# A change to a kernel

A Trainium2 kernel in raw Bass for eight cores. Each change is traced through the code before it is run; then its result is given, and at the end why.

## The inputs

The reference program's inputs, by name, type and shape, before any split over the cores:

~~~text
r_num_features: float32 [2048, 13]
r_cat_features: int32 [2048, 26]
L0_rec_W_num: float32 [13, 64]
L0_rec_b_num: float32 [13, 64]
L0_rec_cat_tables: float32 [26, 1250, 64]
L0_rec_W_Q: float32 [3, 64, 64]
L0_rec_W_K: float32 [3, 64, 64]
L0_rec_W_V: float32 [3, 64, 64]
L0_rec_W_O: float32 [3, 64, 64]
L0_rec_W_Res: float32 [3, 64, 64]
L0_rec_W_final: float32 [1, 2496]
L0_rec_b_final: float32 [1]
~~~

## The kernel

This version passes the check below. Parts that the changes do not touch are left out, as marked.

~~~python
from contextlib import ExitStack
# ... lines 2 to 8 stand in the diff
ACT = mybir.ActivationFunctionType
AX = mybir.AxisListType.X
B, NUM_NUM, NUM_CAT, VOCAB = 2048, 13, 26, 1250
E, L, H = 64, 3, 2
F = NUM_NUM + NUM_CAT
D = E // H
SCALE = float(D) ** -0.5
P = 128
CORES = 8
PER_CORE = B // CORES
J = 3
T = 2
G = 2
TOK = J * F
QROWS = T * F
GROUP = T * J
GROUPS = -(-PER_CORE // GROUP)
CHUNKS = -(-GROUPS // G)
NT = G * T
COLS = CHUNKS * NT
CAT_ROWS = J * NUM_CAT
NUM_ROWS = J * NUM_NUM
PARTS = -(-GROUPS * J // P)
ROWS = -(-GROUPS * J // PARTS)
AHEAD, PAST = 3, 4
STEPS = range(-AHEAD, CHUNKS + PAST)
def groups_in(c):
    return min(G, GROUPS - c * G)
def recsys_attention(nc, num, cat, tables, w_key, w_val, wres_t, w_fin, b_fin, out):
    with ExitStack() as ctx:
        def sb(name, shape, dt=F32):
            return ctx.enter_context(nc.sbuf_tensor(name, shape, dt))
        def bank(name):
            return ctx.enter_context(nc.psum_tensor(name, [P, 512], F32))
        def sem(name):
            return ctx.enter_context(nc.semaphore(name))
        def each_layer(name, layers=L):
            return [sem(f"{name}{n}") for n in range(layers)]
        key_in = sb("key_in", [E, L, T + 1, E])
        wk_sb, wq_sb = key_in[:, :, 0:T, :], key_in[:, :, T, :]
        val_in = sb("val_in", [E, L, T + 1, E])
        wv_sb, wo_sb = val_in[:, :, 0:T, :], val_in[:, :, T, :]
        key_w = sb("key_w", [P, L, H, T, E])
        val_w = sb("val_w", [P, L - 1, T, H, E])
        res_w = sb("res_w", [P, L - 1, T, E])
        fin_in = sb("fin_in", [E, F + T * E])
        fin_w, wres_sb = fin_in[:, 0:F], fin_in[:, F:]
# ... lines 56 to 65 stand in the diff
        halves = sb("halves", [P, T])
        cat_sb = sb("cat_sb", [CAT_ROWS, COLS + 1], I32)
        cat_all = sb("cat_all", [CAT_ROWS, COLS + 1])
        cat_f, base_f = cat_all[:, 0:COLS], cat_all[:, COLS:]
        neg_f = sb("neg_f", [CAT_ROWS, COLS])
        row_sb = sb("row_sb", [CAT_ROWS, COLS], U32)
        num_in = sb("num_in", [G * NUM_ROWS, CHUNKS * T + 2 * E])
        num_sb, num_w, num_b = num_in[:, 0:CHUNKS * T], num_in[:, CHUNKS * T:CHUNKS * T + E], num_in[:, CHUNKS * T + E:]
# ... lines 74 to 83 stand in the diff
        top = [sb(f"top{n}", [QROWS, G, J, H]) for n in range(L)]
        den = [sb(f"den{n}", [QROWS, G, H, J]) for n in range(L)]
        inv = [sb(f"inv{n}", [QROWS, G, H, J]) for n in range(L)]
        mix = [sb(f"mix{n}", [TOK, G * H, J, T, F]) for n in range(L - 1)]
        worth = sb("worth", [QROWS, H, G, J, F])
        gain = sb("gain", [QROWS, H, G, J, F])
        skip = sb("skip", [P, G, J, F])
        num_h = sb("num_h", [QROWS, H, G, J])
        part_h = sb("part_h", [QROWS, H, G, J])
        partial = sb("partial", [QROWS, CHUNKS * G, J])
        partial_skip = sb("partial_skip", [P, CHUNKS * G, J])
        z, size, ez, y = [sb(name, [ROWS, PARTS * T]) for name in ("z", "size", "ez", "y")]
        ps_key, ps_s, ps_t = bank("ps_key"), bank("ps_s"), bank("ps_t")
        ps_val, ps_worth = bank("ps_val"), bank("ps_worth")
        ps_y = [bank(f"ps_y{n}") for n in range(L - 1)]
        ps_x = bank("ps_x")
        kq_loaded = sem("kq_loaded")
        vo_loaded = sem("vo_loaded")
        res_loaded = sem("res_loaded")
        num_loaded = sem("num_loaded")
        fin_loaded = sem("fin_loaded")
        cat_loaded = sem("cat_loaded")
        res_zeroed = sem("res_zeroed")
        blank = sem("blank")
        masks_made = sem("masks_made")
        key_prod = sem("key_prod")
        val_prod = sem("val_prod")
        out_prod = sem("out_prod")
        mixed_kept = sem("mixed_kept")
# ... lines 113 to 128 stand in the diff
        val_ready = each_layer("val_ready")
        s_done = each_layer("s_done")
        top_ready = each_layer("top_ready")
        sub_ready = each_layer("sub_ready")
        exp_ready = each_layer("exp_ready")
        den_ready = each_layer("den_ready")
        inv_ready = each_layer("inv_ready")
        p_ready = each_layer("p_ready", L - 1)
        t_done = each_layer("t_done", L - 1)
        mix_ready = each_layer("mix_ready", L - 1)
        y_done = each_layer("y_done", L - 1)
        gain_ready = sem("gain_ready")
        skip_ready = sem("skip_ready")
        skip_summed = sem("skip_summed")
        num_done = sem("num_done")
        part_done = sem("part_done")
        fin_done = sem("fin_done")
        z_done = sem("z_done")
        e_done = sem("e_done")
        y_step = sem("y_step")
        written = sem("written")
# ... lines 150 to 160 stand in the diff
                sp.dma_start(cat_sb[:], cat).then_inc(cat_loaded, 16)
                sp.dma_start(val_in[:], w_val).then_inc(vo_loaded, 16)
                sp.dma_start(fin_in[:], w_fin).then_inc(fin_loaded, 16)
                sp.wait_ge(res_zeroed, 1)
                for t in range(T):
                    sp.dma_start(res_w[E * t:E * (t + 1), :, t, :], wres_t.rearrange("l i o -> i l o")).then_inc(res_loaded, 16)
                sp.wait_ge(y_step, 6)
                sp.dma_start(out, y[:]).then_inc(written, 16)
                sp.wait_ge(written, 16)
            @block.gpsimd
            def _(pool):
                def gather(c, ns):
                    for n in ns:
                        if n < groups_in(c) * T:
# ... lines 175 to 178 left out
                def multiply_numbers(c):
                    if c:
                        pool.wait_ge(num_ready, c)
                    nc.gpsimd.tensor_tensor(
                        tok_mul[:], num_w.unsqueeze(1).to_broadcast([G * NUM_ROWS, T, E]),
                        num_sb[:, c * T:(c + 1) * T].unsqueeze(2).to_broadcast([G * NUM_ROWS, T, E]),
                        ALU.mult).then_inc(mul_done, 1)
                def add_bias(c):
                    pool.wait_ge(mul_done, c + 1)
                    if c >= 2:
                        pool.wait_ge(x_turned, c - 1)
# ... lines 190 to 201 stand in the diff
                    pool.wait_ge(exp_ready[last_l], c + 1)
                    if c:
                        pool.wait_ge(num_done, c)
                    ng = groups_in(c)
                    nc.gpsimd.tensor_tensor(gain[:, :, 0:ng].rearrange("p h g j k -> p h g (j k)"),
                                            probs[last_l][:, 0:ng].rearrange("p g h j k -> p h g (j k)"),
                                            worth[:, :, 0:ng].rearrange("p h g j k -> p h g (j k)"), ALU.mult).then_inc(gain_ready, 1)
                nc.gpsimd.memset(res_w[:], 0.0).then_inc(res_zeroed, 1)
                nc.gpsimd.memset(ident[:], 0.0)
                nc.gpsimd.memset(same[:], 1.0).then_inc(blank, 1)
                pool.wait_ge(blank, 1)
                nc.gpsimd.affine_select(out=ident[:], in_=ident[:], compare_op=ALU.not_equal, fill=1.0, base=0,
                                        pattern=[[-1, P]], channel_multiplier=1)
                nc.gpsimd.affine_select(out=same[:], in_=same[:], compare_op=ALU.is_ge, fill=0.0, base=0,
                                        pattern=[[-F, J]], channel_multiplier=1).then_inc(blank, 1)
# ... lines 217 to 224 stand in the diff
                pool.wait_ge(num_loaded, 16)
                multiply_numbers(0)
                add_bias(0)
                gather(1, range(NT // 2))
                for i in STEPS:
                    ahead3, ahead2, ahead1, this, past1, past2, past3, past4 = chunks_at(i)
                    if ahead3:
                        if ahead3 >= 2:
                            pool.wait_ge(x_turned, ahead3 - 1)
                        gather(ahead3, range(NT // 2, NT))
# ... lines 235 to 239 left out
                    if ahead3 is not None and ahead3 >= 2:
                        pool.wait_ge(x_turned, ahead3 - 1)
                        gather(ahead3, range(NT // 2))
                    if past2 is not None:
                        multiply_worth(past2)
                for k in range(2):
                    pool.wait_ge(gathered[k], 16 * T * sum(groups_in(c) for c in range(k, CHUNKS, 2)))
            @block.tensor
            def _(pe):
                def turn(c):
                    ng = groups_in(c)
# ... lines 251 to 286 stand in the diff
                        for h in range(H):
                            k = (g * H + h) * P
                            last = nc.tensor.transpose(ps_t[0:TOK, k:k + QROWS], probs[n][:, g, h, :, :].rearrange("p j k -> p (j k)"),
                                                       ident[0:QROWS, 0:QROWS])
                    last.then_inc(t_done[n], 1)
                def score(n, c):
                    for g in range(groups_in(c)):
                        for j in range(J):
                            k = (g * J + j) * H * F
                            last = nc.tensor.matmul(ps_s[0:QROWS, k:k + H * F], x_diag[n][:, g, j, :, :].rearrange("p t q -> p (t q)"),
                                                    keys[n][:, g, j, :, :].rearrange("p h k -> p (h k)"),
                                                    start=True, stop=True, skip_group_check=True)
# ... lines 299 to 305 stand in the diff
                            for t in range(T):
                                last = nc.tensor.matmul(ps_y[n][E * t:E * (t + 1), g * TOK:(g + 1) * TOK], vals[n][:, g, t, h, :],
                                                        mix[n][:, g * H + h, :, t, :],
                                                        start=False, stop=(h == H - 1), skip_group_check=True)
                    last.then_inc(y_done[n], 1)
                def wait(s, count):
                    if count > 0:
                        pe.wait_ge(s, count)
                pe.wait_ge(kq_loaded, 16)
                for h, ps in enumerate((ps_key, ps_t)):
                    rows = slice(D * h, D * (h + 1))
                    for n in range(L):
                        last = nc.tensor.matmul(ps[:, n * E:(n + 1) * E], wk_sb[rows, n, :, :].rearrange("o t i -> o (t i)"),
                                                wq_sb[rows, n, :], start=True, stop=True, skip_group_check=True)
                    last.then_inc(key_prod, 1)
                pe.wait_ge(vo_loaded, 16)
                for h, ps in enumerate((ps_val, ps_worth)):
                    rows = slice(D * h, D * (h + 1))
                    for n in range(L - 1):
                        nc.tensor.matmul(ps[:, n * E:(n + 1) * E], wv_sb[rows, n, :, :].rearrange("o t i -> o (t i)"),
                                         wo_sb[rows, n, :], start=True, stop=True, skip_group_check=True)
                    nc.tensor.matmul(ps[0:E, (L - 1) * E:L * E], wo_sb[rows, L - 1, :], wv_sb[rows, L - 1, 0, :],
                                     start=True, stop=True, skip_group_check=True).then_inc(val_prod, 1)
                pe.wait_ge(masks_made, 1)
                turn(0)
                pe.wait_ge(fin_loaded, 16 * 2)
                pe.wait_ge(mixed_kept, 1)
                for h in range(H):
                    nc.tensor.matmul(ps_s[:, h * F:(h + 1) * F], mixed_w[:, h, :, :].rearrange("e t i -> e (t i)"), fin_w,
# ... lines 335 to 341 stand in the diff
                    if past2 is not None:
                        wait(*turned_taken)
                        pe.wait_ge(p_ready[1], past2 + 1)
# ... lines 345 to 366 stand in the diff
                    if past2 is not None:
                        pe.wait_ge(val_ready[1], past2 + 1)
# ... lines 369 to 388 stand in the diff
                        wait(*turned_taken)
                        pe.wait_ge(p_ready[0], this + 1)
                        turn_probs(0, this)
                        turned_taken = (mix_ready[0], this + 1)
                    if past1 is not None:
# ... lines 394 to 411 stand in the diff
                        pe.wait_ge(val_ready[0], this + 1)
# ... lines 413 to 460 stand in the diff
                    copy(keys[n][:, 0:ng].rearrange("p g j h k -> p h (g j) k"),
                         ps_key[:, 0:H * G * TOK].rearrange("p (h n k) -> p h n k", h=H, k=F)[:, :, 0:ng * J]).then_inc(key_ready[n], 1)
                def take_values(n, c):
                    ng = groups_in(c)
                    act.wait_ge(val_done[n], c + 1)
                    copy(vals[n][:, 0:ng].rearrange("p g t h e -> p (g t h e)"), ps_val[0:TOK, 0:ng * T * H * E]).then_inc(val_ready[n], 1)
                def take_worth(c):
                    ng = groups_in(c)
                    act.wait_ge(val_done[last_l], c + 1)
                    if c:
                        act.wait_ge(gain_ready, c)
                    copy(worth[:, :, 0:ng].rearrange("p h g j k -> p h (g j k)"),
                         ps_worth[0:QROWS, 0:H * G * TOK].rearrange("p (h x) -> p h x", h=H)[:, :, 0:ng * TOK]).then_inc(val_ready[last_l], 1)
                def spread(n, c, js=range(J)):
                    k = groups_in(c) * H
                    act.wait_ge(t_done[n], c + 1)
                    for j in js:
                        last = nc.scalar.activation(mix[n][:, 0:k, j, :, :].rearrange("p n t q -> p n (t q)"), mix_t[:, 0:k, 0:QROWS],
                                                    ACT.Copy, scale=same[0:TOK, j:j + 1])
                    if j == J - 1:
                        last.then_inc(mix_ready[n], 1)
                def exponentials(n, c):
                    ng = groups_in(c)
                    act.wait_ge(sub_ready[n], c + 1)
                    nc.scalar.activation(probs[n][:, 0:ng], probs[n][:, 0:ng], ACT.Exp, scale=SCALE).then_inc(exp_ready[n], 1)
# ... lines 486 to 502 stand in the diff
                        take_keys(0, this)
# ... lines 504 to 530 stand in the diff
                        spread(0, this, (0,))
                    if past1 is not None:
                        exponentials(1, past1)
# ... lines 534 to 540 stand in the diff
            def _(dve):
                def sums(n, c):
                    ng = groups_in(c)
                    dve.wait_ge(exp_ready[n], c + 1)
                    nc.vector.tensor_reduce(den[n][:, 0:ng], probs[n][:, 0:ng], AX, ALU.add).then_inc(den_ready[n], 1)
                def invert(n, c):
                    ng = groups_in(c)
                    dve.wait_ge(den_ready[n], c + 1)
                    nc.vector.reciprocal(inv[n][:, 0:ng], den[n][:, 0:ng]).then_inc(inv_ready[n], 1)
                def probabilities(n, c):
                    k = groups_in(c) * H * J
                    dve.wait_ge(inv_ready[n], c + 1)
                    whole = probs[n][:].rearrange("p g h j k -> p (g h j) k")[:, 0:k]
                    nc.vector.tensor_tensor(whole, whole,
                                            inv[n][:].rearrange("p g h j -> p (g h j)")[:, 0:k].unsqueeze(2).to_broadcast([QROWS, k, F]),
                                            ALU.mult).then_inc(p_ready[n], 1)
                def maxima(n, c):
                    dve.wait_ge(s_done[n], c + 1)
                    for g in range(groups_in(c)):
                        nc.vector.tensor_reduce(top[n][:, g].rearrange("p j h -> p (j h)"),
                                                ps_s[0:QROWS, g * J * H * F:(g + 1) * J * H * F].rearrange("p (r k) -> p r k", k=F),
                                                AX, ALU.max).then_inc(top_ready[n], 1)
                def subtract(n, c):
                    for g in range(groups_in(c)):
                        dve.wait_ge(top_ready[n], c * G + (g + 1))
                        last = nc.vector.tensor_tensor(
                            probs[n][:, g].rearrange("p h j k -> p j h k"),
# ... lines 568 to 582 stand in the diff
                    nc.vector.tensor_reduce(partial_skip[:, c * G:c * G + ng, :].rearrange("p g j -> p (g j)"),
                                            skip[:, 0:ng].rearrange("p g j f -> p (g j) f"), AX, ALU.add).then_inc(skip_summed, 1)
                def head_logits(c):
                    ng = groups_in(c)
                    dve.wait_ge(gain_ready, c + 1)
                    nc.vector.tensor_reduce(num_h[:, :, 0:ng], gain[:, :, 0:ng], AX, ALU.add).then_inc(num_done, 1)
                def head_means(c):
                    ng = groups_in(c)
                    dve.wait_ge(inv_ready[last_l], c + 1)
                    dve.wait_ge(num_done, c + 1)
                    nc.vector.tensor_tensor(part_h[:, :, 0:ng], num_h[:, :, 0:ng], inv[last_l][:, 0:ng].rearrange("p g h j -> p h g j"),
                                            ALU.mult).then_inc(part_done, 1)
                def add_heads(c):
                    ng = groups_in(c)
# ... lines 597 to 604 stand in the diff
                nc.vector.tensor_scalar(neg_f[:], cat_f, 0.0, float(VOCAB), ALU.is_lt, ALU.mult).then_inc(idx_step, 1)
                dve.wait_ge(idx_step, 2)
                nc.vector.tensor_tensor(neg_f[:], cat_f, neg_f[:], ALU.add).then_inc(idx_step, 1)
                dve.wait_ge(idx_step, 3)
# ... lines 609 to 616 stand in the diff
                    dve.wait_ge(key_prod, h + 1)
                    for t in range(T):
                        half = slice(E * t, E * (t + 1))
                        last = nc.vector.tensor_copy(key_w[half, :, h, t, :], ps[half, 0:L * E].rearrange("p (n x) -> p n x", n=L))
                    last.then_inc(key_kept, 1)
                for h, ps in enumerate((ps_val, ps_worth)):
                    dve.wait_ge(val_prod, h + 1)
                    for t in range(T):
                        half = slice(E * t, E * (t + 1))
                        last = nc.vector.tensor_copy(val_w[half, :, t, h, :], ps[half, 0:(L - 1) * E].rearrange("p (n x) -> p n x", n=L - 1))
                    last.then_inc(val_kept, 1)
# ... lines 628 to 646 stand in the diff
                        head_logits(past4)
                    if past2 is not None:
                        sums(1, past2)
                        invert(1, past2)
                        probabilities(1, past2)
                    if past3 is not None:
# ... lines 653 to 659 stand in the diff
                    if past3 is not None:
                        skip_logits(past3)
                    if this is not None:
                        maxima(0, this)
                        subtract(0, this)
                    if past4 is not None:
                        add_heads(past4)
                    if past3 is not None:
                        sums(2, past3)
                    if this is not None:
# ... lines 670 to 683 stand in the diff
                dve.wait_ge(y_step, 1)
                nc.vector.scalar_tensor_tensor(out=size[:], in0=z[:], scalar=-1.0, in1=z[:], op0=ALU.mult, op1=ALU.max).then_inc(y_step, 1)
                dve.wait_ge(e_done, 1)
                nc.vector.tensor_scalar(y[:], ez[:], 1.0, None, ALU.add).then_inc(y_step, 1)
                nc.vector.scalar_tensor_tensor(out=z[:], in0=z[:], scalar=0.0, in1=ez[:], op0=ALU.is_ge,
                                               op1=ALU.max).then_inc(y_step, 1)
                dve.wait_ge(y_step, 3)
                nc.vector.reciprocal(size[:], y[:]).then_inc(y_step, 1)
                dve.wait_ge(y_step, 5)
                nc.vector.tensor_tensor(y[:], z[:], size[:], ALU.mult).then_inc(y_step, 1)
def kernel(**inputs):
# ... lines 695 to 701 left out
    def by_number(x):
        return np.ascontiguousarray(x[order].reshape(CHUNKS, G, T, J, NUM_NUM).transpose(1, 4, 3, 0, 2).reshape(G * NUM_ROWS, CHUNKS * T))
    fin = a["W_final"].reshape(F, E)
    shared = {
# ... lines 706 to 708 left out
        "wres_t": a["W_Res"][:L - 1].transpose(0, 2, 1),
        "w_fin": np.concatenate([fin[NUM_NUM:].T, fin[:NUM_NUM].T] + [a["W_Res"][L - 1]] * T, axis=1),
        "b_fin": np.repeat(a["b_final"][None], ROWS, axis=0),
# ... lines 712 to 715 left out
    num_weights = np.concatenate([num_weights] * G)
    cores = []
    for c in range(CORES):
        mine = slice(c * PER_CORE, (c + 1) * PER_CORE)
# ... lines 720 to 722 left out
    args = [nc.dram_tensor(f"in_{name}", x.shape, mybir.dt.from_np(x.dtype), kind="ExternalInput").ap() for name, x in cores[0].items()]
    args.append(nc.dram_tensor("out_y", (ROWS, PARTS * T), F32, kind="ExternalOutput").ap())
    recsys_attention(nc, *args)
    r = run(nc, [{f"in_{k}": v for k, v in x.items()} for x in cores], core_ids=list(range(CORES)))
    def in_order(y):
        rows = np.asarray(y).reshape(ROWS, PARTS, T).transpose(1, 0, 2).reshape(-1, T)[:GROUPS * J]
        return rows.reshape(GROUPS, J, T).transpose(0, 2, 1).reshape(-1)[:PER_CORE]
    return np.ascontiguousarray(np.concatenate([in_order(x["out_y"]) for x in r.results]))
~~~

## The check

Each version is built for the chip and then run in the instruction-level simulator with its race detector on. The run must end, and the outputs must be finite and agree with the reference within bounds. A version can fail by a data race, a semaphore race, a deadlock, NaN or inf, wrong values, a read of memory that it has not written, or a refusal by the build. The simulator fills memory that was never written with NaN and refuses most reads of bytes that still belong to an earlier tile.

## Change 1, to the kernel above

~~~diff
--- before.py
+++ after.py
@@ -2,7 +2,6 @@
 import concourse.bass as bass
 from concourse import mybir
 F32 = mybir.dt.float32
-F32R = mybir.dt.float32r
 I32 = mybir.dt.int32
 U32 = mybir.dt.uint32
 ALU = mybir.AluOpType
@@ -56,10 +55,6 @@
         mixed_w = sb("mixed_w", [E, H, T, E])
         out_w = sb("out_w", [P, H, T, F])
         skip_w = sb("skip_w", [P, F])
-        key_parts = [sb(f"key_{part}", [P, L, H, T, E], F32R) for part in ("hi", "lo")]
-        val_parts = [sb(f"val_{part}", [P, L - 1, T, H, E], F32R) for part in ("hi", "lo")]
-        res_parts = [sb(f"res_{part}", [P, L - 1, T, E], F32R) for part in ("hi", "lo")]
-        out_parts = [sb(f"out_{part}", [P, H, T, F], F32R) for part in ("hi", "lo")]
         fin_b = sb("fin_b", [ROWS, 1])
         ident = sb("ident", [P, P])
         same = sb("same", [P, J])
@@ -74,10 +69,8 @@
         tok_cat = sb("tok_cat", [CAT_ROWS, CHUNKS, G, T, E])
         tok_num = sb("tok_num", [G * NUM_ROWS, 2, T, E])
         tok_mul = sb("tok_mul", [G * NUM_ROWS, T, E])
-        x_hi = [sb(f"x_hi{n}", [P, G, TOK], F32R) for n in range(L)]
-        x_lo = [sb(f"x_lo{n}", [P, G, TOK], F32R) for n in range(L)]
+        x = [sb(f"x{n}", [P, G, J, F]) for n in range(L)]
         x_diag = [sb(f"x_diag{n}", [P, G, J, T, F]) for n in range(L)]
-        x_end = sb("x_end", [P, G, J, F])
         keys = [sb(f"keys{n}", [P, G, J, H, F]) for n in range(L)]
         vals = [sb(f"vals{n}", [TOK, G, T, H, E]) for n in range(L - 1)]
         probs = [sb(f"probs{n}", [QROWS, G, H, J, F]) for n in range(L)]
@@ -113,16 +106,14 @@
         key_kept = sem("key_kept")
         val_kept = sem("val_kept")
         out_kept = sem("out_kept")
-        hi_made = sem("hi_made")
-        parts_made = sem("parts_made")
         idx_step = sem("idx_step")
         mul_done = sem("mul_done")
         num_ready = sem("num_ready")
         gathered = [sem(f"gathered{k}") for k in range(2)]
         x_turned = sem("x_turned")
-        hi_ready = each_layer("hi_ready")
-        lo_ready = each_layer("lo_ready")
-        diag_ready = each_layer("diag_ready")
+        x_ready = each_layer("x_ready")
+        upper_ready = each_layer("upper_ready")
+        lower_ready = each_layer("lower_ready")
         key_done = each_layer("key_done")
         key_ready = each_layer("key_ready")
         val_done = each_layer("val_done")
@@ -150,11 +141,15 @@
         tab_rows = tables.rearrange("c v e -> (c v) e")
         mix_t = ps_t[0:TOK, :].rearrange("p (n q) -> p n q", q=P)
         last_l = L - 1
-        KEYS_MADE, VALS_MADE, RES_MADE, OUT_MADE = 1, 2, 3, 4
         def chunks_at(i):
             return [i - lag if 0 <= i - lag < CHUNKS else None for lag in range(-AHEAD, PAST + 1)]
-        def even(ng):
-            return ng * TOK + ng * TOK % 2
+        half_rows = [slice(E * t, E * (t + 1)) for t in range(T)]
+        def new_tokens(n, ng, rows):
+            if n:
+                return ps_y[n - 1][rows, 0:ng * TOK].rearrange("p (g j f) -> p g j f", g=ng, j=J)
+            return ps_x[rows, 0:ng * TOK].rearrange("p (g f j) -> p g j f", g=ng, j=J)
+        def flat_tokens(n, ng):
+            return x[n][:, 0:ng].rearrange("p g j f -> p (g j f)")
         with nc.Block() as block:
             @block.sync
             def _(sp):
@@ -190,12 +185,12 @@
                     nc.gpsimd.tensor_tensor(tok_num[:, c % 2], tok_mul[:],
                                             num_b.unsqueeze(1).to_broadcast([G * NUM_ROWS, T, E]), ALU.add).then_inc(num_ready, 1)
                 def multiply_skip(c):
-                    pool.wait_ge(diag_ready[last_l], c + 1)
+                    pool.wait_ge(x_ready[last_l], c + 1)
                     if c:
                         pool.wait_ge(skip_summed, c)
                     ng = groups_in(c)
                     nc.gpsimd.tensor_tensor(skip[:, 0:ng].rearrange("p g j f -> p (g j) f"),
-                                            x_end[:, 0:ng].rearrange("p g j f -> p (g j) f"),
+                                            x[last_l][:, 0:ng].rearrange("p g j f -> p (g j) f"),
                                             skip_w[:].unsqueeze(1).to_broadcast([P, ng * J, F]), ALU.mult).then_inc(skip_ready, 1)
                 def multiply_worth(c):
                     pool.wait_ge(val_ready[last_l], c + 1)
@@ -217,8 +212,8 @@
                 pool.wait_ge(blank, 2)
                 nc.gpsimd.affine_select(out=same[:], in_=same[:], compare_op=ALU.is_ge, fill=0.0, base=F - 1,
                                         pattern=[[F, J]], channel_multiplier=-1)
-                for x in x_diag:
-                    last = nc.gpsimd.memset(x[:], 0.0)
+                for diag in x_diag:
+                    last = nc.gpsimd.memset(diag[:], 0.0)
                 last.then_inc(masks_made, 1)
                 pool.wait_ge(idx_step, 5)
                 gather(0, range(NT))
@@ -251,36 +246,30 @@
                     pe.wait_ge(gathered[c % 2], 16 * T * (c // 2 * G + ng))
                     pe.wait_ge(num_ready, c + 1)
                     if c:
-                        pe.wait_ge(diag_ready[0], c)
+                        pe.wait_ge(upper_ready[0], c)
+                        pe.wait_ge(lower_ready[0], c)
                     for g in range(ng):
                         nc.tensor.transpose(ps_x[:, g * TOK:g * TOK + CAT_ROWS],
                                             tok_cat[:, c, g, :, :].rearrange("p t e -> p (t e)"), ident[0:CAT_ROWS, 0:CAT_ROWS])
                     rows = ng * NUM_ROWS
                     nc.tensor.transpose(ps_x[:, 0:G * TOK].rearrange("p (g x) -> p g x", g=G)[:, 0:ng, CAT_ROWS:TOK],
                                         tok_num[0:rows, c % 2].rearrange("p t e -> p (t e)"), ident[0:rows, 0:rows]).then_inc(x_turned, 1)
-                def by_parts(out, w_parts, x_parts, stop=True):
-                    for k, (w, x) in enumerate(((0, 0), (0, 1), (1, 0))):
-                        last = nc.tensor.matmul(out, w_parts[w], x_parts[x], start=(k == 0), stop=(stop and k == 2), skip_group_check=True)
-                    return last
-                def flat(parts, *at):
-                    names = "abcd"[:len(parts[0].shape) - 1 - len(at)]
-                    return [x[(slice(None), *at)].rearrange(f"p {' '.join(names)} -> p ({' '.join(names)})") for x in parts]
-                def x_parts(n, ng):
-                    return [x[:].rearrange("p g x -> p (g x)")[:, 0:even(ng)] for x in (x_hi[n], x_lo[n])]
                 def project_keys(n, c):
                     ng = groups_in(c)
                     for h in range(H):
-                        last = by_parts(ps_key[:, h * G * TOK:h * G * TOK + even(ng)], flat(key_parts, n, h), x_parts(n, ng))
+                        last = nc.tensor.matmul(ps_key[:, h * G * TOK:h * G * TOK + ng * TOK], key_w[:, n, h, :, :].rearrange("p t e -> p (t e)"),
+                                                flat_tokens(n, ng), start=True, stop=True, skip_group_check=True)
                     last.then_inc(key_done[n], 1)
                 def project_values(n, c):
                     for g in range(groups_in(c)):
-                        last = by_parts(ps_val[0:TOK, g * T * H * E:(g + 1) * T * H * E], (x_hi[n][:, g, :], x_lo[n][:, g, :]),
-                                        flat(val_parts, n))
+                        last = nc.tensor.matmul(ps_val[0:TOK, g * T * H * E:(g + 1) * T * H * E], x[n][:, g, :, :].rearrange("p j f -> p (j f)"),
+                                                val_w[:, n, :, :, :].rearrange("p t h e -> p (t h e)"), start=True, stop=True, skip_group_check=True)
                     last.then_inc(val_done[n], 1)
                 def project_worth(c):
                     ng = groups_in(c)
                     for h in range(H):
-                        last = by_parts(ps_worth[0:QROWS, h * G * TOK:h * G * TOK + even(ng)], flat(out_parts, h), x_parts(last_l, ng))
+                        last = nc.tensor.matmul(ps_worth[0:QROWS, h * G * TOK:h * G * TOK + ng * TOK], out_w[:, h, :, :].rearrange("p t f -> p (t f)"),
+                                                flat_tokens(last_l, ng), start=True, stop=True, skip_group_check=True)
                     last.then_inc(val_done[last_l], 1)
                 def turn_probs(n, c):
                     for g in range(groups_in(c)):
@@ -299,7 +288,8 @@
                     last.then_inc(s_done[n], 1)
                 def skip_into(n, c):
                     ng = groups_in(c)
-                    by_parts(ps_y[n][:, 0:even(ng)], flat(res_parts, n), x_parts(n, ng), stop=False)
+                    nc.tensor.matmul(ps_y[n][:, 0:ng * TOK], res_w[:, n, :, :].rearrange("p t e -> p (t e)"), flat_tokens(n, ng),
+                                     start=True, stop=False, skip_group_check=True)
                 def mix_values(n, c):
                     for g in range(groups_in(c)):
                         for h in range(H):
@@ -335,7 +325,8 @@
                                      start=True, stop=True, skip_group_check=True)
                 nc.tensor.matmul(ps_s[:, H * F:(H + 1) * F], wres_sb, fin_w,
                                  start=True, stop=True, skip_group_check=True).then_inc(out_prod, 1)
-                keys_taken = values_taken = turned_taken = (None, 0)
+                turned_taken = keys_taken = (key_kept, H)
+                values_taken = (mixed_kept, 1)
                 scores_taken = (out_kept, 1)
                 for i in STEPS:
                     ahead3, ahead2, ahead1, this, past1, past2, past3, past4 = chunks_at(i)
@@ -345,22 +336,21 @@
                         turn_probs(1, past2)
                         turned_taken = (mix_ready[1], past2 + 1)
                     if past3 is not None:
-                        pe.wait_ge(parts_made, OUT_MADE)
                         wait(val_ready[last_l], past3)
                         project_worth(past3)
                     if this is not None:
-                        pe.wait_ge(diag_ready[0], this + 1)
+                        pe.wait_ge(upper_ready[0], this + 1)
+                        pe.wait_ge(lower_ready[0], this + 1)
                         pe.wait_ge(key_ready[0], this + 1)
                         wait(*scores_taken)
                         score(0, this)
                         scores_taken = (sub_ready[0], this + 1)
                     if past1 is not None:
                         wait(*keys_taken)
-                        pe.wait_ge(lo_ready[1], past1 + 1)
+                        pe.wait_ge(x_ready[1], past1 + 1)
                         project_keys(1, past1)
                         keys_taken = (key_ready[1], past1 + 1)
                     if this is not None:
-                        pe.wait_ge(parts_made, VALS_MADE)
                         wait(*values_taken)
                         project_values(0, this)
                         values_taken = (val_ready[0], this + 1)
@@ -369,20 +359,22 @@
                         pe.wait_ge(mix_ready[1], past2 + 1)
                         mix_values(1, past2)
                     if this is not None:
-                        pe.wait_ge(parts_made, RES_MADE)
-                        wait(diag_ready[1], this)
+                        pe.wait_ge(res_loaded, 16 * T)
+                        wait(upper_ready[1], this)
+                        wait(lower_ready[1], this)
                         skip_into(0, this)
                     if ahead1:
                         turn(ahead1)
                     if past1 is not None:
-                        pe.wait_ge(diag_ready[1], past1 + 1)
+                        pe.wait_ge(upper_ready[1], past1 + 1)
+                        pe.wait_ge(lower_ready[1], past1 + 1)
                         pe.wait_ge(key_ready[1], past1 + 1)
                         wait(*scores_taken)
                         score(1, past1)
                         scores_taken = (sub_ready[1], past1 + 1)
                     if past2 is not None:
                         wait(*keys_taken)
-                        pe.wait_ge(lo_ready[2], past2 + 1)
+                        pe.wait_ge(x_ready[2], past2 + 1)
                         project_keys(2, past2)
                         keys_taken = (key_ready[2], past2 + 1)
                     if this is not None:
@@ -394,18 +386,19 @@
                         wait(*values_taken)
                         project_values(1, past1)
                         values_taken = (val_ready[1], past1 + 1)
-                        wait(diag_ready[2], past1)
+                        wait(upper_ready[2], past1)
+                        wait(lower_ready[2], past1)
                         skip_into(1, past1)
                     if past2 is not None:
-                        pe.wait_ge(diag_ready[2], past2 + 1)
+                        pe.wait_ge(upper_ready[2], past2 + 1)
+                        pe.wait_ge(lower_ready[2], past2 + 1)
                         pe.wait_ge(key_ready[2], past2 + 1)
                         wait(*scores_taken)
                         score(2, past2)
                         scores_taken = (sub_ready[2], past2 + 1)
                     if ahead1 is not None:
-                        pe.wait_ge(parts_made, KEYS_MADE)
                         wait(*keys_taken)
-                        pe.wait_ge(lo_ready[0], ahead1 + 1)
+                        pe.wait_ge(x_ready[0], ahead1 + 1)
                         project_keys(0, ahead1)
                         keys_taken = (key_ready[0], ahead1 + 1)
                     if this is not None:
@@ -413,48 +406,27 @@
                         pe.wait_ge(mix_ready[0], this + 1)
                         mix_values(0, this)
                 pe.wait_ge(fin_done, CHUNKS)
-                pe.wait_ge(diag_ready[0], CHUNKS)
+                pe.wait_ge(upper_ready[0], CHUNKS)
+                pe.wait_ge(lower_ready[0], CHUNKS)
                 for part in range(PARTS):
                     rows = slice(part * ROWS, (part + 1) * ROWS)
-                    for x, ones in ((partial, same[0:QROWS, 0:T]), (partial_skip, halves[:])):
-                        last = nc.tensor.matmul(ps_x[0:ROWS, part * T:(part + 1) * T], x[:].rearrange("p s j -> p (s j)")[:, rows], ones,
-                                                start=(x is partial), stop=(x is partial_skip), skip_group_check=True)
+                    for sums, ones in ((partial, same[0:QROWS, 0:T]), (partial_skip, halves[:])):
+                        last = nc.tensor.matmul(ps_x[0:ROWS, part * T:(part + 1) * T], sums[:].rearrange("p s j -> p (s j)")[:, rows], ones,
+                                                start=(sums is partial), stop=(sums is partial_skip), skip_group_check=True)
                 last.then_inc(z_done, 1)
             @block.scalar
             def _(act):
                 def copy(to, of):
                     return nc.scalar.activation(to, of, ACT.Copy)
-                def tokens(ng, rows):
-                    return ps_x[rows, 0:ng * TOK].rearrange("p (g f j) -> p g j f", g=ng, j=J)
-                def sums(n, ng, rows):
-                    return ps_y[n - 1][rows, 0:ng * TOK].rearrange("p (g j f) -> p g j f", g=ng, j=J)
-                def take_high(n, ng, x):
-                    copy(x_hi[n][:, 0:ng].rearrange("p g (j f) -> p g j f", j=J), x).then_inc(hi_ready[n], 1)
-                def take_halves(n, ng, xs):
-                    for t, x in enumerate(xs):
-                        last = copy(x_diag[n][E * t:E * (t + 1), 0:ng, :, t, :], x)
-                    last.then_inc(diag_ready[n], 1)
-                half_rows = [slice(E * t, E * (t + 1)) for t in range(T)]
-                def take_x_high(c):
-                    ng = groups_in(c)
-                    act.wait_ge(x_turned, c + 1)
-                    take_high(0, ng, tokens(ng, slice(0, P)))
-                def take_x_halves(c):
-                    ng = groups_in(c)
-                    act.wait_ge(lo_ready[0], c + 1)
-                    take_halves(0, ng, [tokens(ng, rows) for rows in half_rows])
-                def take_y_high(n, c):
-                    ng = groups_in(c)
-                    act.wait_ge(y_done[n], c + 1)
-                    take_high(n + 1, ng, sums(n + 1, ng, slice(0, P)))
-                def take_y_halves(n, c):
-                    ng = groups_in(c)
-                    act.wait_ge(lo_ready[n + 1], c + 1)
-                    if n + 1 == last_l:
-                        if c:
-                            act.wait_ge(skip_ready, c)
-                        copy(x_end[:, 0:ng], sums(n + 1, ng, slice(0, P)))
-                    take_halves(n + 1, ng, [sums(n + 1, ng, rows) for rows in half_rows])
+                def take_tokens(n, c):
+                    ng = groups_in(c)
+                    act.wait_ge(y_done[n - 1] if n else x_turned, c + 1)
+                    if n == last_l and c:
+                        act.wait_ge(skip_ready, c)
+                    copy(x[n][:, 0:ng], new_tokens(n, ng, slice(0, P))).then_inc(x_ready[n], 1)
+                def take_upper(n, c):
+                    ng = groups_in(c)
+                    copy(x_diag[n][half_rows[0], 0:ng, :, 0, :], new_tokens(n, ng, half_rows[0])).then_inc(upper_ready[n], 1)
                 def take_keys(n, c):
                     ng = groups_in(c)
                     act.wait_ge(key_done[n], c + 1)
@@ -486,17 +458,9 @@
                 act.dma_start(key_in[:], w_key).then_inc(kq_loaded, 16)
                 act.dma_start(num_in[:], num).then_inc(num_loaded, 16)
                 act.dma_start(fin_b[:], b_fin).then_inc(fin_loaded, 16)
-                act.wait_ge(key_kept, H)
-                copy(key_parts[0][:], key_w[:]).then_inc(hi_made, 1)
-                act.wait_ge(val_kept, H)
-                copy(val_parts[0][:], val_w[:]).then_inc(hi_made, 1)
-                act.wait_ge(res_loaded, 16 * T)
-                copy(res_parts[0][:], res_w[:]).then_inc(hi_made, 1)
                 act.wait_ge(masks_made, 1)
-                take_x_high(0)
-                take_x_halves(0)
-                act.wait_ge(out_kept, 1)
-                copy(out_parts[0][:], out_w[:]).then_inc(hi_made, 1)
+                take_tokens(0, 0)
+                take_upper(0, 0)
                 for i in STEPS:
                     ahead3, ahead2, ahead1, this, past1, past2, past3, past4 = chunks_at(i)
                     if this is not None:
@@ -504,27 +468,27 @@
                     if past2 is not None:
                         take_values(1, past2)
                     if past1 is not None:
-                        take_y_high(0, past1)
+                        take_tokens(1, past1)
                     if past2 is not None:
                         spread(1, past2)
                     if past1 is not None:
-                        take_y_halves(0, past1)
+                        take_upper(1, past1)
                     if past3 is not None:
                         exponentials(2, past3)
+                    if past1 is not None:
+                        take_keys(1, past1)
                     if this is not None:
                         exponentials(0, this)
-                    if past1 is not None:
-                        take_keys(1, past1)
-                    if past2 is not None:
-                        take_y_high(1, past2)
+                    if past2 is not None:
+                        take_tokens(2, past2)
                     if past3 is not None:
                         take_worth(past3)
                     if this is not None:
                         take_values(0, this)
                     if past2 is not None:
-                        take_y_halves(1, past2)
+                        take_upper(2, past2)
                     if ahead1:
-                        take_x_high(ahead1)
+                        take_tokens(0, ahead1)
                     if past2 is not None:
                         take_keys(2, past2)
                     if this is not None:
@@ -534,7 +498,7 @@
                     if this is not None:
                         spread(0, this, range(1, J))
                     if ahead1:
-                        take_x_halves(ahead1)
+                        take_upper(0, ahead1)
                 act.wait_ge(y_step, 2)
                 nc.scalar.activation(ez[:], size[:], ACT.Exp, scale=-1.0).then_inc(e_done, 1)
             @block.vector
@@ -568,15 +532,10 @@
                             ps_s[0:QROWS, g * J * H * F:(g + 1) * J * H * F].rearrange("p (j h k) -> p j h k", j=J, h=H),
                             top[n][:, g].unsqueeze(3).to_broadcast([QROWS, J, H, F]), ALU.subtract)
                     last.then_inc(sub_ready[n], 1)
-                def low_part(n, c):
-                    ng = groups_in(c)
-                    dve.wait_ge(hi_ready[n], c + 1)
-                    if n:
-                        whole = ps_y[n - 1][:, 0:ng * TOK].rearrange("p (g j f) -> p g j f", g=ng, j=J)
-                    else:
-                        whole = ps_x[:, 0:ng * TOK].rearrange("p (g f j) -> p g j f", g=ng, j=J)
-                    nc.vector.tensor_tensor(x_lo[n][:, 0:ng].rearrange("p g (j f) -> p g j f", j=J), whole,
-                                            x_hi[n][:, 0:ng].rearrange("p g (j f) -> p g j f", j=J), ALU.subtract).then_inc(lo_ready[n], 1)
+                def take_lower(n, c):
+                    ng = groups_in(c)
+                    dve.wait_ge(x_ready[n], c + 1)
+                    nc.vector.tensor_copy(x_diag[n][half_rows[1], 0:ng, :, 1, :], x[n][half_rows[1], 0:ng]).then_inc(lower_ready[n], 1)
                 def skip_logits(c):
                     ng = groups_in(c)
                     dve.wait_ge(skip_ready, c + 1)
@@ -597,8 +556,8 @@
                     dve.wait_ge(part_done, c + 1)
                     nc.vector.tensor_tensor(partial[:, c * G:c * G + ng, :], part_h[:, 0, 0:ng], part_h[:, 1, 0:ng],
                                             ALU.add).then_inc(fin_done, 1)
-                for x in (key_w, val_w, out_w, halves):
-                    nc.vector.memset(x[:], 0.0)
+                for blank_w in (key_w, val_w, out_w, halves):
+                    nc.vector.memset(blank_w[:], 0.0)
                 dve.wait_ge(cat_loaded, 16)
                 nc.vector.tensor_copy(cat_all[:], cat_sb[:]).then_inc(idx_step, 1)
                 dve.wait_ge(idx_step, 1)
@@ -609,8 +568,8 @@
                 nc.vector.tensor_scalar(cat_f, neg_f[:], 0.0, float(VOCAB - 1), ALU.max, ALU.min).then_inc(idx_step, 1)
                 dve.wait_ge(idx_step, 4)
                 nc.vector.tensor_scalar(row_sb[:], cat_f, base_f, None, ALU.add).then_inc(idx_step, 1)
-                for x in (partial, partial_skip):
-                    nc.vector.memset(x[:, GROUPS:, :], 0.0)
+                for sums_of in (partial, partial_skip):
+                    nc.vector.memset(sums_of[:, GROUPS:, :], 0.0)
                 for t in range(T):
                     nc.vector.memset(halves[E * t:E * (t + 1), t:t + 1], 1.0)
                 for h, ps in enumerate((ps_key, ps_t)):
@@ -628,19 +587,13 @@
                 for h, ps in enumerate((ps_val, ps_worth)):
                     last = nc.vector.tensor_copy(mixed_w[:, h, :, :], ps[0:E, (L - 1) * E:L * E].unsqueeze(1).to_broadcast([E, T, E]))
                 last.then_inc(mixed_kept, 1)
-                def low_weights(k, whole, parts):
-                    dve.wait_ge(hi_made, k)
-                    nc.vector.tensor_tensor(parts[1][:], whole[:], parts[0][:], ALU.subtract).then_inc(parts_made, 1)
-                low_weights(KEYS_MADE, key_w, key_parts)
-                low_part(0, 0)
-                low_weights(VALS_MADE, val_w, val_parts)
+                dve.wait_ge(masks_made, 1)
+                take_lower(0, 0)
                 dve.wait_ge(out_prod, 1)
                 for t in range(T):
                     half = slice(E * t, E * (t + 1))
                     nc.vector.tensor_copy(out_w[half, :, t, :], ps_s[half, 0:H * F].rearrange("p (h f) -> p h f", h=H))
                 nc.vector.tensor_copy(skip_w[:], ps_s[:, H * F:(H + 1) * F]).then_inc(out_kept, 1)
-                low_weights(RES_MADE, res_w, res_parts)
-                low_weights(OUT_MADE, out_w, out_parts)
                 for i in STEPS:
                     ahead3, ahead2, ahead1, this, past1, past2, past3, past4 = chunks_at(i)
                     if past4 is not None:
@@ -653,7 +606,7 @@
                         maxima(2, past3)
                         subtract(2, past3)
                     if past1 is not None:
-                        low_part(1, past1)
+                        take_lower(1, past1)
                     if past4 is not None:
                         invert(2, past4)
                         head_means(past4)
@@ -670,14 +623,14 @@
                         sums(0, this)
                         invert(0, this)
                     if past2 is not None:
-                        low_part(2, past2)
+                        take_lower(2, past2)
                     if this is not None:
                         probabilities(0, this)
                     if past1 is not None:
                         maxima(1, past1)
                         subtract(1, past1)
                     if ahead1:
-                        low_part(0, ahead1)
+                        take_lower(0, ahead1)
                 dve.wait_ge(fin_loaded, 16 * 2)
                 dve.wait_ge(z_done, 1)
                 nc.vector.tensor_scalar(z[:], ps_x[0:ROWS, 0:PARTS * T], fin_b[:, 0:1], None, ALU.add).then_inc(y_step, 1)
~~~

### Trace

1. Hunks, in order.
- F32R and the four hi/lo weight pairs go. `x_hi`, `x_lo` and `x_end` become `x` ([P, G, J, F] fp32, one per layer).
- `hi_made`, `parts_made`, `hi_ready`, `lo_ready`, `diag_ready` become `x_ready`, `upper_ready`, `lower_ready`.
- `half_rows`, `new_tokens`, `flat_tokens` are added outside the block.
- Pool: `multiply_skip` reads `x[last_l]` after `x_ready`; loop names change.
- PE: single fp32 matmuls replace three-part sums; waits and initial `*_taken` pairs change.
- ACT: `take_tokens` and `take_upper`; preamble copies go; `take_keys(1)` moves ahead of `exponentials(0)`.
- DVE: `take_lower` replaces `low_part`; `low_weights` goes; a `masks_made` wait is added.

2. Names. `x` is now read inside nested engine functions, so any `for x in` left there would make it local. The printed ones became `diag`, `sums`, `blank_w`, `sums_of`. In PE, `sums` hides nothing, since the function `sums` belongs to DVE, where `sums_of` is used. No printed nested function still binds `x`. Lines 175-178 and 235-239 are unseen.

3. Shapes. GROUPS = ceil(256/6) = 43, CHUNKS = 22, and the last chunk has ng = 1. `project_keys` moves 234 columns, or 117 at the end; ranges end at 468 of 512. fp32 output at start 234 is word-aligned. `project_values` has 117 stationary columns and 256 moving columns; two g's fill 512. `project_worth` writes 78 partitions. All are fp32 operands from SBUF to PSUM. The `even` padding was tied to the F32R operands and goes with them. SBUF use falls.

4. Accumulation. Keys, values and worth use start and stop in one matmul; a second `first_mm` in the bank clears bits, not data, and nothing adds later. `skip_into` starts on all 128 partitions and ng*TOK columns; `mix_values` adds with `start=False` to exactly those columns. The PSUM page's per-quadrant bits therefore stand set where needed.

5. Weights: who writes them before PE reads? `key_kept` rises once per h, to 2. The first `project_keys(0,0)`, at i = -1, waits `(key_kept, H)`, which covers `key_w` and the readers of `ps_key` and `ps_t`. `values_taken = (mixed_kept, 1)` comes from a DVE instruction issued after the `val_w` copies; VectorE is strict FIFO. It also covers reads of `ps_val` and `ps_worth`. `out_w` and `skip_w` are covered by `scores_taken = (out_kept, 1)` at `score(0,0)`, ahead of any `project_worth`. `res_w` has `wait_ge(res_loaded, 16 * T)`, the full count of both DMAs, and the zeroing precedes those through `res_zeroed`. No removed copy leaves a reader behind.

6. Preamble order. DVE waits `masks_made`, then `x_ready[0] >= 1`. ACT needs `x_turned >= 1`; PE `turn(0)` needs gathers (after `idx_step` 5, issued by DVE earlier) and numbers. PE's `mixed_kept` wait is met before DVE stops at `take_lower(0,0)`. `out_prod` follows. No cycle. The zeroing of `x_diag` is ordered before both half writers.

7. Can ACT overwrite `x[0]` too soon? Middle trip, i = 5: `take_tokens(0,6)`. Readers of chunk 5: `project_keys` (ACT passed `key_done[0]` 6 in `take_keys`), `project_values` (ACT passed `val_done[0]` 6), `skip_into(0,5)` (issued on PE before `turn(6)`, and matmuls complete in order, so `x_turned` 7 covers it), and DVE's `take_lower(0,5)` (`turn(6)` waited `lower_ready[0]` 6). Closed.

8. `x[1]` at i = 5: `take_tokens(1,4)`. Chunk 3 readers: keys were taken at i = 4; `take_values(1,3)` stands just earlier in this trip; `skip_into(1,3)` and `score(1,3)` (which waited `lower_ready[1]` 4) ran on PE at i = 4 before `mix_values(0,4)`, whose `y_done[0]` 5 is awaited. Closed.

9. `x[2]` at i = 5: `take_tokens(2,3)` now precedes `take_worth(2)`, so does `project_worth(2)` still read? It is issued on PE early in trip 5, before `mix_values(1,3)`, and ACT waits `y_done[1]` 4. `take_lower(2,2)` was awaited by `score(2,2)` in trip 4. Pool's read is closed by `skip_ready` 3, for chunks 0 to 2.

10. That `skip_ready` wait moved ahead of `take_worth`: a cycle? The pool call to `multiply_skip` is left out. In trip 5 DVE runs `skip_logits(2)` before `maxima(0,5)`, and ACT needs `sub_ready[0]` for `exponentials(0,5)` before `take_tokens(2,3)`. ACT is thus already behind `skip_ready` 3 through an unchanged chain. In the tail, where `this` is None, pool's chunk 2 counterpart itself waits only for `x_ready[2]` of the prior trip and the previous `skip_summed`; the pool calls issued ahead of it have waits too, and their full order is not printed.

11. `x_diag` halves. Before `take_upper(n,c)`, ACT has run `exponentials(n,c-1)`, hence `sub_ready`, hence that score's end. Before `take_lower(n,c)`, DVE itself waited `s_done[n]` for c-1: `maxima(0,this)` precedes `take_lower(0,ahead1)`; `maxima(2,past3)` precedes `take_lower(2,past2)`; for layer 1 it ran the trip before. Score waits both new semaphores. Starts are partition 64 on both sides.

12. PSUM collisions. DVE now reads `x` in SBUF, so ACT alone reads `ps_x` and `ps_y` in the loop. `turn(6)` waits upper and lower 6; `skip_into(0,5)` waits layer-1 counts 5, meaning chunk 4; `skip_into(1,4)` waits layer-2 counts 4, meaning chunk 3. Lower implies the full-width copy, and upper is the later ACT read. The closing `ps_x` matmuls wait 22 on both.

13. Moved `take_keys(1,4)` ahead of `exponentials(0,5)`: PE reaches `project_keys(1,4)` after `score(0,5)`, needing `key_ready[0]` 6, `x_ready[1]` 5 and `sub_ready[2]` 3, none of which needs that exponential. DVE's `take_lower(2,3)` before `probabilities(0,5)` needs `take_tokens(2,3)`; PE meets `mix_values(1,3)` before `turn_probs(0,5)`. No cycle. At i = -1 only `project_keys(0,0)` runs of the layer work, with `x_ready[0]` 1 from the preamble.

14. Weighing. No fault found. The riskiest access is `take_tokens(2,c)` over `x[2]`, closed by `y_done[1]` behind `project_worth` and by `skip_ready`. Remaining doubt lies in the unseen pool lines. The forecast is a pass.

Verdict before the run: it passes the check (chance of passing: 88 in 100).

### Result

The version passed the check.

## Why change 1 passed

A near version failed with a data race:

~~~text
PsumBankConflict: PSUM bank conflict (core 0): Activation READ(ps_x) and the earlier DVE READ(ps_x) both use PSUM bank 7, partitions 64-95, and nothing orders them: the earlier instruction is DVE instruction #24 and engine Activation is only synchronized with DVE instructions through #9.
Prior Instruction I-3647 : DVE TensorCopy wait:S[x_turned]>=1 out=[dt.float32@x_diag0_set+29991:[[468, 64], [78, 6], [1, 39]]] in=[dt.float32@ps_x_set+32768:[[512, 64], [117, 2], [1, 3], [3, 39]]]  update:S[lower_ready0]++1
[cut]
~~~

From that version to this one:

~~~diff
--- before.py
+++ after.py
@@ -535,6 +535,6 @@
                 def take_lower(n, c):
                     ng = groups_in(c)
-                    dve.wait_ge(y_done[n - 1] if n else x_turned, c + 1)
-                    nc.vector.tensor_copy(x_diag[n][half_rows[1], 0:ng, :, 1, :], new_tokens(n, ng, half_rows[1])).then_inc(lower_ready[n], 1)
+                    dve.wait_ge(x_ready[n], c + 1)
+                    nc.vector.tensor_copy(x_diag[n][half_rows[1], 0:ng, :, 1, :], x[n][half_rows[1], 0:ng]).then_inc(lower_ready[n], 1)
                 def skip_logits(c):
                     ng = groups_in(c)
~~~

The change could most easily have broken where ACT and DVE divide each new chunk. Before it, DVE's `low_part` read `ps_x` or `ps_y` between two ACT reads: it waited `hi_ready`, and `take_x_halves` and `take_y_halves` waited `lo_ready`. Those waits are gone, and `take_upper` has none of its own.

What keeps this right is `take_lower`: it waits `x_ready[n]` and copies `x[n][half_rows[1], 0:ng]`, an SBUF buffer that ACT has filled. In the loop DVE then reads neither `ps_x` nor `ps_y`, and the two ACT reads stand on one queue.

The near version waited on `x_turned` and read `new_tokens(n, ng, half_rows[1])`. Its message names a DVE TensorCopy with `wait:S[x_turned]>=1`, from `ps_x` into `x_diag0`, against an Activation read of bank 7, partitions 64-95. `take_upper` reads only partitions 0-63, so the Activation is the full-width copy in `take_tokens(0, c)`, likely chunk 0; that part is cut. Neither read waited for the other: each waited for PE through `x_turned`.

The rule comes from the message and the PSUM page of the Trainium skill: two engines may not access one bank and quadrant at once, two reads included. By that page the near version could collide on a chip; not run.

The trace in hindsight. The forecast was right. Step 12 decided it: DVE reads `x` in SBUF, so ACT alone reads `ps_x` and `ps_y` in the loop; the near version's message reports the opposite case. Step 2's "No printed nested function still binds `x`" is false: `by_number(x)`, nested in `kernel`, binds it. No printed function inside `recsys_attention` does.

The counts recomputed for trip 5 hold: `y_done[1]` 4, `skip_ready` 3, `sub_ready[2]` 3, `key_ready[0]` 6. Step 9 does not list `project_keys(2,2)` among the readers of `x[2]`; `take_keys(2,2)` in trip 4 closes it. Step 10's tail rested on pool lines that were left out; the pass settles for the simulator that no deadlock arises there. Step 2's unseen lines raised no failure either.

To carry over. When a change removes the semaphores that kept ACT and DVE reads of one PSUM bank apart, check for each remaining reader whether it still reads PSUM, and if so which wait orders it against the other engine's read of the same quadrant.
